# A change to a kernel

A Trainium2 kernel in raw Bass. Each change is traced through the code before it is run; then its result is given, and at the end why.

## The inputs

From the reference program:

~~~python
kernel_name = 'mk_dlrm_tower_d1_rec_r8_455df3'
~~~

The reference program's inputs, by name, type and shape:

~~~text
dense_ctx: float32 [2048, 16]
ids: int32 [2048, 27]
tbl_0: float32 [1000, 128]
tbl_1: float32 [1250, 128]
tbl_2: float32 [125000, 128]
tbl_3: float32 [1250, 128]
tbl_4: float32 [1250, 128]
tbl_5: float32 [1000, 128]
tbl_6: float32 [12500, 128]
tbl_7: float32 [12500, 128]
tbl_8: float32 [1000, 128]
tbl_9: float32 [1250, 128]
tbl_10: float32 [1250, 128]
tbl_11: float32 [12500, 128]
tbl_12: float32 [1000, 128]
tbl_13: float32 [1250, 128]
tbl_14: float32 [1000, 128]
tbl_15: float32 [1000, 128]
tbl_16: float32 [1250, 128]
tbl_17: float32 [1000, 128]
tbl_18: float32 [1250, 128]
tbl_19: float32 [12500, 128]
tbl_20: float32 [1250, 128]
tbl_21: float32 [1000, 128]
tbl_22: float32 [12500, 128]
tbl_23: float32 [12500, 128]
tbl_24: float32 [12500, 128]
tbl_25: float32 [12500, 128]
tbl_26: float32 [1250, 128]
W_top1: float32 [367, 512]
b_top1: float32 [512]
W_top2: float32 [512, 256]
b_top2: float32 [256]
W_top3: float32 [256, 1]
~~~

## The kernel

This version passes the check below.

~~~python
import concourse.bass as bass
from concourse import mybir
from contextlib import ExitStack
P = 128
BATCH = 2048
NF = 27
ST = 4
NS = BATCH // (ST * P)
TABLE_ROWS = [1000, 1250, 125000, 1250, 1250, 1000, 12500, 12500, 1000, 1250, 1250, 12500, 1000, 1250, 1000, 1000,
              1250, 1000, 1250, 12500, 1250, 1000, 12500, 12500, 12500, 12500, 1250]
HOT = [f for f in range(NF) if TABLE_ROWS[f] == 1000] + [26, 20]
HALF = 18
COLD = [f for f in range(NF) if f not in HOT and f != HALF] + [HALF]
SLOTS = COLD + HOT
NH, NC = len(HOT), len(COLD)
TABLES = HOT + [HALF]
NT = len(TABLES)
CR = 125
CHUNKS = [TABLE_ROWS[f] // CR for f in TABLES]
FROM = [sum(CHUNKS[:h]) for h in range(NT + 1)]
NCH = FROM[NH]
NX = CHUNKS[NH]
CH = max(CHUNKS)
KINDS = sorted(set(CHUNKS))
CR0 = 112
NDIST = (NF - 1) // 2
JC = 9
KC = NF // JC
KP = JC * NDIST
ND = 16
D0 = P - KP
D1 = ND - D0
KROWS = [P, KP + D1 + 1, KP]
H1, H2 = 512, 256
M1, M2 = H1 // P, H2 // P
SC = P // 2
WN = 2 * NF
SG = 32
BS = 8
NB_DOT = SG // BS
RP = NF - 1
SR = NF * RP + 1 + NDIST
TG = 4
NG = -(-NC // TG)
BACK = 3
NGX = (NC - 1) // TG
PART_ROWS = [TG * BACK, NC - 1 - TG * BACK]
ROWS_IN = [0, 1, 2, 0]
NI = 4
NO = 4
NB = 4
PLACE = [h % NB for h in range(NH)] + [3]
BEFORE = [max([g for g in range(h) if PLACE[g] == PLACE[h]], default=-1) for h in range(NT)]
LAG1 = 2
LAG2 = 3
STORED = 16 * (4 + 2)
assert ST == 4 and LAG1 < LAG2 < ST and NCH % NO == 0 and NH % 2 == 0 and NX == 10 and NGX == BACK + 1 == NG - 1
def pair_rows():
    rows = []
    for j in range(NF):
        for d in range(1, NDIST + 1):
            if j + d < NF:
                of = j, j + d
            elif j < NF - 1:
                of = j + 1, j + d - RP
            else:
                of = 0, NDIST + d
            a, b = SLOTS[of[0]], SLOTS[of[1]]
            hi, lo = max(a, b), min(a, b)
            rows.append(hi * (hi - 1) // 2 + lo)
    return rows
def dlrm_tower(nc, x):
    fp32, f32r, i32 = mybir.dt.float32, mybir.dt.float32r, mybir.dt.int32
    ALU = mybir.AluOpType
    ACT = mybir.ActivationFunctionType
    with ExitStack() as ctx:
        def sb(name, shape, dt=fp32):
            return ctx.enter_context(nc.sbuf_tensor(name, shape, dt))
        def ps(name, shape):
            return ctx.enter_context(nc.psum_tensor(name, shape, fp32))
        def sem(name):
            return ctx.enter_context(nc.semaphore(name))
        eT = sb("eT", [P, 2, P // 2, NF + NH, 2])
        table_hi = sb("table_hi", [CR, FROM[NT], P], f32r)
        table_lo = sb("table_lo", [CR, FROM[NT], P], f32r)
        rows = [sb(f"rows{i}", [P, NC, P]) for i in range(max(ROWS_IN) + 1)]
        hot_ids = [sb(f"hot_ids{i}", [P, ST * P], i32) for i in range(NI)]
        half_ids = sb("half_ids", [P, ST * P], i32)
        onehot = sb("onehot", [CR, NO, ST * P], f32r)
        row_number = sb("row_number", [P, len(KINDS), CH])
        cold_ids = sb("cold_ids", [P, NS * ST, NC], i32)
        ident = sb("ident", [P, P])
        dots = [sb(f"dots{i}", [P, WN, SG]) for i in range(2)]
        zT = [sb(f"zT{i}", [P, KC, P]) for i in range(2)]
        w1 = sb("w1", [P, KC, H1])
        w2 = sb("w2", [P, M1, H2])
        w3 = sb("w3", [P, M2])
        b2 = sb("b2", [P, M2])
        h1 = sb("h1", [P, M1, P])
        h2 = sb("h2", [P, M2, P])
        results = sb("results", [1, 2, P])
        y = [results[:, i, :] for i in range(2)]
        places = [dots[0][0:CR, :, :].rearrange("p i g -> p (i g)"), dots[1][0:CR, :, :].rearrange("p i g -> p (i g)"),
                  w2[0:CR, :, :].rearrange("p c n -> p (c n)"), w1[0:CR, :, :].rearrange("p c n -> p (c n)")]
        staging = [places[PLACE[h]][:, 0:CHUNKS[h] * P].rearrange("p (c d) -> p c d", d=P) for h in range(NT)]
        scratch = [nc.dram_tensor(f"dots_scratch{i}", (SR, P), fp32, kind="Internal").ap() for i in range(2)]
        ps_hot = [ps(f"ps_hot{i}", [P, ST * P]) for i in range(2)]
        ps_tr = [ps(f"ps_tr{i}", [P, TG, P]) for i in range(2)]
        ps_dot = [ps(f"ps_dot{i}", [P, ST * P]) for i in range(2)]
        ps_h1 = ps("ps_h1", [P, M1, P])
        ps_h2 = ps("ps_h2", [P, 4, P])
        last_h1 = [ps_hot[0][:, 0:P], ps_hot[1][:, 0:P], ps_tr[0][:, 0, :], ps_tr[1][:, 0, :]]
        last_h2 = [ps_dot[0][:, 0:P], ps_h1[:, 0, :]]
        banks = [ps_hot[0], ps_hot[1], ps_dot[0], ps_dot[1]]
        cold_ids_ready = [sem(f"cold_ids_ready{part}") for part in range(2)]
        hot_ids_ready = [sem(f"hot_ids_ready{i}") for i in range(NI)]
        raw_ready = [sem(f"raw_ready{h}") for h in range(NT)]
        first_ready = [sem(f"first_ready{part}") for part in range(2)]
        w1_ready = sem("w1_ready")
        w2_ready = sem("w2_ready")
        w3_ready = sem("w3_ready")
        b2_ready = sem("b2_ready")
        dense_ready = [sem(f"dense_ready{i}") for i in range(2)]
        row_number_ready = sem("row_number_ready")
        ident_zero = sem("ident_zero")
        ident_ready = sem("ident_ready")
        cleared = sem("cleared")
        hi_ready = sem("hi_ready")
        lo_ready = sem("lo_ready")
        onehot_ready = sem("onehot_ready")
        onehot_used = sem("onehot_used")
        half_ids_ready = sem("half_ids_ready")
        half_onehot_ready = sem("half_onehot_ready")
        half_onehot_used = sem("half_onehot_used")
        half_read = sem("half_read")
        hot_read = [sem(f"hot_read{i}") for i in range(2)]
        rows_ready = [[sem(f"rows_ready{t}_{part}") for part in range(2)] for t in range(ST)]
        transposed = [sem(f"transposed{t}") for t in range(ST)]
        tr_read = [sem(f"tr_read{i}") for i in range(2)]
        dot_done = sem("dot_done")
        dot_read = [sem(f"dot_read{i}") for i in range(2)]
        dots_stored = [sem(f"dots_stored{i}") for i in range(2)]
        z_ready = [sem(f"z_ready{i}") for i in range(2)]
        l1_done = sem("l1_done")
        h1_ready = sem("h1_ready")
        l2_done = sem("l2_done")
        h2_ready = sem("h2_ready")
        l3_done = sem("l3_done")
        l1_part_done = sem("l1_part_done")
        h1_part_ready = [sem(f"h1_part_ready{i}") for i in range(2)]
        l2_part_done = sem("l2_part_done")
        h2_part_ready = sem("h2_part_ready")
        y_ready = sem("y_ready")
        y_stored = [sem(f"y_stored{i}") for i in range(2)]
        z_last = [sem(f"z_last{c}") for c in range(KC)]
        sync_waited = sem("sync_waited")
        block = ctx.enter_context(nc.Block())
        def tile(n, t):
            return ST * n + t
        def uses(n, t):
            return (ST // 2) * n + t // 2
        def column0(t):
            return NH * (t // 2)
        def bank_reads(n, t, k):
            return 2 * tile(n, t) + k // 2
        def copy_products(copy, i, k):
            of = banks[k][:, 0:BS * WN].rearrange("p (g w) -> p w g", w=WN)
            return copy(dots[i][:, :, BS * k:BS * k + BS], of)
        def landed(n, part, final):
            return 16 * (PART_ROWS[part] * (n + 1) + (final and part == 1))
        def groups(final):
            return NG if final else NGX
        def tr_pair(t, g, final):
            return (groups(final) * t + g) % 2
        def bank_uses(n, t, g, final):
            return (NGX * ST // 2) * n + (groups(final) * t + g) // 2
        def banks_through(n, t, pair, final):
            return (NGX * ST // 2) * n + (groups(final) * (t + 1) + 1 - pair) // 2
        def hot_uses(n, h):
            return (NH // 2) * n + h // 2
        def ids_uses(n, h):
            return len(range(h % NI, NH, NI)) * n + h // NI
        def chunks(h):
            return range(FROM[h], FROM[h + 1])
        def parts(h):
            return 2 if h == 0 else 1
        def part_of(h, part):
            size = CHUNKS[h] // parts(h)
            return size * part, size * (part + 1)
        def splits(h, part=1):
            return part + 1 if h == 0 else h + 2
        def in_table(table, h, part):
            a, b = part_of(h, part)
            return table[:, FROM[h] + a:FROM[h] + b]
        def halves(n, c):
            return NX * (2 * n + c)
        def behind(n, t, lag):
            return (n, t - lag) if t >= lag else (n - 1, ST + t - lag)
        LAST = [(NS - 1, t) for t in range(ST)]
        def group(g):
            return range(TG * g, min(TG * g + TG, NC))
        def load_table(engine, h, part=0):
            a, b = part_of(h, part)
            of = x["hot"][h].rearrange("(p c) d -> p c d", p=CR)
            for at in (slice(0, CR0), slice(CR0, CR)):
                engine.dma_start(staging[h][at, a:b], of[at, a:b])\
                      .then_inc(raw_ready[h] if h else first_ready[part], 16)
        def store_dots(engine, i, groups):
            for s in groups:
                c, b = s // 2, s % 2
                at = SC * c + b
                to = scratch[i][1:1 + NF * RP, SG * s:SG * s + SG].rearrange("(j i) g -> j i g", i=RP)
                engine.dma_start(to, dots[i][at:at + WN - 1:2, NF * b + 1:NF * b + NF, :]).then_inc(dots_stored[i], 16)
        def store_first(engine, i, b):
            to = scratch[i][1 + NF * RP:SR, :].rearrange("i (c b g) -> c b i g", b=2, g=SG)[:, b]
            engine.dma_start(to, dots[i][b:b + SC + 1:SC, NF * b + NF - NDIST:NF * b + NF, :])\
                  .then_inc(dots_stored[i], 16)
        def load_pairs(engine, i, c, signal):
            pairs = bass.AP(scratch[i].tensor, (JC * c * (RP + 1) + 1) * P, [[(RP + 1) * P, JC], [P, NDIST], [1, P]])
            engine.dma_start(zT[i][0:KP, c, :], pairs).then_inc(signal, 16)
        @block.sync
        def _(sp):
            def wait(signal, count):
                sp.wait_ge(signal, count)
                sp.sem_inc(sync_waited, 1)
            def load_hot_ids(n, h):
                ids = x["hot_ids"][h:h + 1, bass.ds(n * (ST * P), ST * P)].rearrange("a s -> (a s)")
                sp.dma_start(hot_ids[h % NI][:, :], ids.partition_broadcast(P))\
                  .then_inc(hot_ids_ready[h % NI], 16)
            def load_half_ids(n):
                ids = x["hot_ids"][NH:NH + 1, bass.ds(n * (ST * P), ST * P)].rearrange("a s -> (a s)")
                sp.dma_start(half_ids[:, :], ids.partition_broadcast(P)).then_inc(half_ids_ready, 16)
            def load_weights():
                sp.wait_ge(lo_ready, splits(NH))
                at = 0
                for c in range(KC):
                    k = KROWS[c] - (c == 1)
                    sp.dma_start(w1[0:k, c, :], x["w1"][at:at + k, :]).then_inc(w1_ready, 16)
                    at += k
                bias_row = w1[KROWS[1] - 1:KROWS[1], 1, :]
                sp.dma_start(bias_row, x["b1"].rearrange("(a n) -> a n", a=1)).then_inc(w1_ready, 16)
                with nc.allow_non_contiguous_dma(reason="256 weights onto the partitions, once"):
                    sp.dma_start(w3[:, :], x["w3"].rearrange("(m p) o -> p (m o)", p=P)).then_inc(w3_ready, 16)
                    sp.dma_start(b2[:, :], x["b2"].rearrange("(m p) -> p m", p=P)).then_inc(b2_ready, 16)
                sp.dma_start(w2[:, :, :], x["w2"].rearrange("(c p) n -> p c n", p=P)).then_inc(w2_ready, 16)
                sp.wait_ge(cleared, 2)
            def supertile(n, first=False, final=False):
                for h in range(NI, NH):
                    if first:
                        sp.wait_ge(lo_ready, splits(BEFORE[h]))
                        load_table(sp, h)
                    wait(onehot_ready, NCH * n + FROM[h - NI + 1])
                    load_hot_ids(n, h)
                if first:
                    sp.wait_ge(lo_ready, splits(BEFORE[NH]))
                    load_table(sp, NH)
                    load_weights()
                if not final:
                    wait(onehot_ready, NCH * (n + 1))
                for t in range(ST):
                    i = t % 2
                    end = final and t == ST - 1
                    samples = bass.ds(tile(n, t) * P, P)
                    wait(z_ready[i], 16 * KC * uses(n, t))
                    wait(dot_read[0], 2 * tile(n, t) + 2)
                    wait(dot_read[1], 2 * tile(n, t) + 2)
                    store_dots(sp, i, range(2) if end else range(4))
                    for b in range(1 if end else 2):
                        store_first(sp, i, b)
                    if not (first and t == 0):
                        wait(l1_done, tile(n, t) - 1)
                    sp.dma_start(zT[i][KP:P, 0, :], x["dense"][0:D0, samples]).then_inc(dense_ready[i], 16)
                    sp.dma_start(zT[i][KP:KP + D1, 1, :], x["dense"][D0:ND, samples]).then_inc(dense_ready[i], 16)
                    if not final:
                        load_hot_ids(n + 1, t)
                    if not final and t == 2:
                        wait(half_onehot_ready, halves(n, 2))
                        load_half_ids(n + 1)
                    wait(dots_stored[i], STORED * (uses(n, t) + 1))
                    for c in range(KC):
                        if not end:
                            load_pairs(sp, i, c, z_ready[i])
                        elif c != 1:
                            load_pairs(sp, i, c, z_last[c])
            sp.dma_start(cold_ids[:, 0:ST, :], x["cold_ids"][:, 0:ST, :]).then_inc(cold_ids_ready[0], 16)
            load_hot_ids(0, 0)
            load_table(sp, 0, 1)
            load_hot_ids(0, 1)
            load_table(sp, 2)
            load_hot_ids(0, 2)
            load_hot_ids(0, 3)
            load_half_ids(0)
            sp.dma_start(cold_ids[:, ST:, :], x["cold_ids"][:, ST:, :]).then_inc(cold_ids_ready[1], 16)
            supertile(0, first=True)
            with sp.Fori(1, NS - 1) as n:
                supertile(n)
            supertile(NS - 1, final=True)
            for i in range(2):
                sp.wait_ge(y_stored[i], 16 * (ST // 2) * NS)
                sp.wait_ge(dots_stored[i], STORED * (ST // 2) * NS)
        @block.gpsimd
        def _(pool):
            pool.iota(row_number[:, 0, :], pattern=[[1, CH]], base=0, channel_multiplier=KINDS[0],
                      allow_small_or_imprecise_dtypes=True).then_inc(row_number_ready, 1)
            pool.iota(row_number[:, 1, :], pattern=[[1, CH]], base=0, channel_multiplier=KINDS[1],
                      allow_small_or_imprecise_dtypes=True).then_inc(row_number_ready, 1)
            pool.memset(ident[:, :], 0.0).then_inc(ident_zero, 1)
            pool.wait_ge(ident_zero, 1)
            pool.affine_select(out=ident[:, :], in_=ident[:, :], compare_op=ALU.not_equal, fill=1.0, base=0,
                               pattern=[[-1, P]], channel_multiplier=1).then_inc(ident_ready, 1)
            for k in range(NS * ST):
                n, t = k // ST, k % ST
                if k in (0, ST):
                    pool.wait_ge(cold_ids_ready[k // ST], 16)
                final = n == NS - 1
                n0, t0 = max([(m, u) for m in range(NS) for u in range(ST) if ROWS_IN[u] == ROWS_IN[t] and (m, u) < (n, t)],
                             default=(-1, 0))
                for f in range(NC if final else NC - 1):
                    g = f // TG
                    if f % TG == 0 and n0 >= 0 and g < groups(n0 == NS - 1):
                        pool.wait_ge(transposed[t0], NGX * n0 + g + 1)
                    pool.indirect_dma_start(
                        out=rows[ROWS_IN[t]][:, f, :], out_offset=None, in_=x["cold"][f][:, :],
                        in_offset=bass.IndirectOffsetOnAxis(ap=cold_ids[:, k, f:f + 1], axis=0),
                    ).then_inc(rows_ready[t][g // BACK], 16)
        @block.vector
        def _(dve):
            def split_low(h, part=0):
                a, b = part_of(h, part)
                dve.wait_ge(hi_ready, splits(h, part))
                dve.tensor_tensor(in_table(table_lo, h, part), staging[h][:, a:b], in_table(table_hi, h, part),
                                  ALU.subtract).then_inc(lo_ready, 1)
            def half_onehots(n, c, pairs):
                dve.wait_ge(half_ids_ready, 16 * (n + 1))
                for j in pairs:
                    if c == 0 and j < NO:
                        dve.wait_ge(onehot_used, NCH * n + NCH - NO + j + 1)
                    elif j >= NO:
                        dve.wait_ge(half_onehot_used, halves(n, c) + 2 * (j - NO + 1))
                    elif j == 0:
                        dve.wait_ge(half_onehot_used, halves(n, c))
                    for b in range(2):
                        k = 2 * j + b
                        row = row_number[0:CR, KINDS.index(CHUNKS[NH]), k:k + 1]
                        dve.tensor_scalar(onehot[:, j % NO, 2 * P * b:2 * P * b + 2 * P],
                                          half_ids[0:CR, 2 * P * c:2 * P * c + 2 * P], row, None, ALU.is_equal)\
                           .then_inc(half_onehot_ready, 1)
            def supertile(n, first=False, final=False):
                if not first:
                    dve.wait_ge(half_onehot_used, halves(n, 0))
                for h in range(NH):
                    if first:
                        split_low(h)
                    dve.wait_ge(hot_ids_ready[h % NI], 16 * (ids_uses(n, h) + 1))
                    for c in chunks(h):
                        if first and h == 0 and c == part_of(0, 1)[0]:
                            split_low(0, 1)
                        if not (first and c < NO):
                            dve.wait_ge(onehot_used, NCH * n + c - NO + 1)
                        k = c - FROM[h]
                        row = row_number[0:CR, KINDS.index(CHUNKS[h]), k:k + 1]
                        dve.tensor_scalar(onehot[:, c % NO, :], hot_ids[h % NI][0:CR, :], row, None,
                                          ALU.is_equal).then_inc(onehot_ready, 1)
                if first:
                    split_low(NH)
                if not final:
                    half_onehots(n, 0, range(NX // 2))
                for t in range(ST):
                    i = t % 2
                    for g in range(groups(final)):
                        if tr_pair(t, g, final) == 1:
                            f = group(g)
                            dve.wait_ge(transposed[t], NGX * n + g + 1)
                            if not (first and t == 0):
                                dve.wait_ge(dot_done, NB_DOT * (tile(n, t) - 1))
                            at = column0(t) + f[0]
                            dve.tensor_copy(eT[:, i, :, at:at + len(f), :],
                                            ps_tr[1][:, 0:len(f), :].rearrange("d f (q b) -> d q f b", b=2))\
                               .then_inc(tr_read[1], 1)
                    if not final and t == 1:
                        half_onehots(n, 1, range(NO))
                    dve.wait_ge(dots_stored[i], STORED * uses(n, t))
                    for k in (0, 2):
                        dve.wait_ge(dot_done, NB_DOT * tile(n, t) + k + 1)
                        copy_products(dve.tensor_copy, i, k).then_inc(dot_read[0], 1)
                    if not final and t == 1:
                        half_onehots(n, 1, range(NO, NX // 2))
            for i in range(2):
                dve.memset(zT[i][96:P, 1, :], 1.0).then_inc(cleared, 1)
            for i in range(2):
                dve.memset(ps_dot[i][:, :], 0.0).then_inc(cleared, 1)
            dve.wait_ge(row_number_ready, 2)
            supertile(0, first=True)
            with dve.Fori(1, NS - 1) as n:
                supertile(n)
            supertile(NS - 1, final=True)
            for m in range(2, M1):
                dve.wait_ge(l1_part_done, m + 1)
                dve.tensor_scalar(h1[:, m, :], last_h1[m], 0.0, None, ALU.max).then_inc(h1_part_ready[1], 1)
        @block.scalar
        def _(act):
            def split_high(h, part=0):
                a, b = part_of(h, part)
                act.wait_ge(raw_ready[h] if h else first_ready[part], 32)
                act.copy(in_table(table_hi, h, part), staging[h][:, a:b]).then_inc(hi_ready, 1)
            def half_out(n, c):
                act.wait_ge(half_onehot_used, halves(n, c) + NX)
                if c:
                    act.wait_ge(dot_done, NB_DOT * (tile(n, 1) + 1))
                at = column0(2 * c) + NC - 1
                act.copy(eT[:, :, :, at, :], ps_hot[0][:, 0:2 * P].rearrange("d (i q b) -> d i q b", i=2, b=2))\
                   .then_inc(half_read, 1)
            def hidden1(n, t):
                act.wait_ge(l1_done, tile(n, t) + 1)
                act.activation(h1[:, :, :], ps_h1[:, :, :], ACT.Relu).then_inc(h1_ready, 1)
            def hidden2(n, t):
                act.wait_ge(l2_done, tile(n, t) + 1)
                for m in range(M2):
                    act.activation(h2[:, m, :], ps_h2[:, m, :], ACT.Relu, bias=b2[:, m:m + 1]).then_inc(h2_ready, 1)
            def output(n, t, ending=False):
                act.wait_ge(l3_done, tile(n, t) + 1)
                if ending:
                    act.wait_ge(y_stored[t % 2], 16 * uses(n, t))
                elif not (isinstance(n, int) and tile(n, t) == 0):
                    before = behind(n, t, 1)
                    act.wait_ge(y_stored[before[1] % 2], 16 * (uses(*before) + 1))
                act.copy(y[t % 2], ps_h2[0:1, M2, :]).then_inc(y_ready, 1)
            def store_y(n, t):
                act.wait_ge(y_ready, tile(n, t) + 1)
                act.dma_start(x["y"][bass.ds(tile(n, t) * P, P), :].rearrange("s o -> o s"), y[t % 2])\
                   .then_inc(y_stored[t % 2], 16)
            def products_out(n, t):
                i = t % 2
                act.wait_ge(dots_stored[i], STORED * uses(n, t))
                for k in (1, 3):
                    act.wait_ge(dot_done, NB_DOT * tile(n, t) + k + 1)
                    copy_products(act.copy, i, k).then_inc(dot_read[1], 1)
            def transposed_out(n, t, g, first):
                f = group(g)
                act.wait_ge(transposed[t], NGX * n + g + 1)
                if not (first and t == 0):
                    act.wait_ge(dot_done, NB_DOT * (tile(n, t) - 1))
                at = column0(t) + f[0]
                act.copy(eT[:, t % 2, :, at:at + len(f), :],
                         ps_tr[0][:, 0:len(f), :].rearrange("d f (q b) -> d q f b", b=2)).then_inc(tr_read[0], 1)
            def supertile(n, first=False, final=False):
                if not first:
                    act.wait_ge(dot_done, NB_DOT * ST * n)
                for h in range(NH):
                    act.wait_ge(onehot_used, NCH * n + FROM[h + 1])
                    act.copy(eT[:, :, :, NC + h:NC + h + NH + 1:NH, :],
                             ps_hot[h % 2][:, :].rearrange("d (a i q b) -> d i q a b", a=2, i=2, b=2))\
                       .then_inc(hot_read[h % 2], 1)
                    if first and h + NB < NH:
                        split_high(h + NB)
                    if first and h == BEFORE[NH]:
                        split_high(NH)
                if not final:
                    half_out(n, 0)
                for t in range(ST):
                    end = final and t == ST - 1
                    own = [g for g in range(groups(final)) if tr_pair(t, g, final) == 0]
                    for g in own:
                        if not (end and g >= BACK):
                            transposed_out(n, t, g, first)
                    if first and t == LAG2:
                        act.wait_ge(b2_ready, 16)
                    if not (first and t < LAG2):
                        hidden2(*behind(n, t, LAG2))
                    if not (first and t < LAG1):
                        hidden1(*behind(n, t, LAG1))
                    for g in own:
                        if end and g >= BACK:
                            transposed_out(n, t, g, first)
                    if not (first and t < LAG2):
                        output(*behind(n, t, LAG2))
                    products_out(n, t)
                    if not final and t == 1:
                        half_out(n, 1)
                    if not (first and t < LAG2):
                        store_y(*behind(n, t, LAG2))
            load_table(act, 0, 0)
            load_table(act, 1)
            load_table(act, 3)
            split_high(0, 0)
            split_high(0, 1)
            for h in range(1, NB):
                split_high(h)
            supertile(0, first=True)
            with act.Fori(1, NS - 1) as n:
                supertile(n)
            supertile(NS - 1, final=True)
            act.wait_ge(dot_read[0], 2 * ST * NS)
            act.wait_ge(dot_read[1], 2 * ST * NS)
            act.wait_ge(z_ready[1], 16 * KC * uses(*LAST[ST - 1]))
            store_dots(act, 1, range(2, 4))
            store_first(act, 1, 1)
            hidden2(*LAST[1])
            hidden1(*LAST[2])
            output(*LAST[1])
            store_y(*LAST[1])
            act.wait_ge(dots_stored[1], STORED * (uses(*LAST[3]) + 1))
            load_pairs(act, 1, 1, z_last[1])
            hidden2(*LAST[2])
            output(*LAST[2], ending=True)
            store_y(*LAST[2])
            for m in range(2):
                act.wait_ge(l1_part_done, m + 1)
                act.activation(h1[:, m, :], last_h1[m], ACT.Relu).then_inc(h1_part_ready[0], 1)
            for m in range(M2):
                act.wait_ge(l2_part_done, m + 1)
                act.activation(h2[:, m, :], last_h2[m], ACT.Relu, bias=b2[:, m:m + 1]).then_inc(h2_part_ready, 1)
            output(*LAST[3], ending=True)
            store_y(*LAST[3])
        @block.tensor
        def _(pe):
            def lookups(n, first):
                for h in range(NH):
                    if first:
                        pe.wait_ge(lo_ready, splits(h, 0))
                    pe.wait_ge(hot_read[h % 2], hot_uses(n, h))
                    if h < 2 and not first:
                        pe.wait_ge(dot_read[h], bank_reads(n, 0, h) - 1)
                    for c in chunks(h):
                        if first and h == 0 and c == part_of(0, 1)[0]:
                            pe.wait_ge(lo_ready, splits(0, 1))
                        pe.wait_ge(onehot_ready, NCH * n + c + 1)
                        pe.matmul(ps_hot[h % 2][:, :], table_hi[:, c, :], onehot[:, c % NO, :],
                                  start=(c == FROM[h]), stop=False)
                        pe.matmul(ps_hot[h % 2][:, :], table_lo[:, c, :], onehot[:, c % NO, :],
                                  start=False, stop=(c == FROM[h + 1] - 1)).then_inc(onehot_used, 1)
            def half_lookup(n, c, first):
                if c == 0:
                    pe.wait_ge(hot_read[0], hot_uses(n, NH))
                    if first:
                        pe.wait_ge(lo_ready, splits(NH))
                else:
                    pe.wait_ge(dot_read[0], 2 * tile(n, 1) + 1)
                for k in range(NX):
                    j, b = k // 2, k % 2
                    pe.wait_ge(half_onehot_ready, halves(n, c) + k + 1)
                    of = onehot[:, j % NO, 2 * P * b:2 * P * b + 2 * P]
                    pe.matmul(ps_hot[0][:, 0:2 * P], table_hi[:, FROM[NH] + k, :], of, start=(k == 0), stop=False)
                    pe.matmul(ps_hot[0][:, 0:2 * P], table_lo[:, FROM[NH] + k, :], of, start=False, stop=(k == NX - 1))\
                      .then_inc(half_onehot_used, 1)
            def transposes(n, t, g, final):
                if g in (0, BACK):
                    part = g // BACK
                    pe.wait_ge(rows_ready[t][part], landed(n, part, final))
                pair = tr_pair(t, g, final)
                pe.wait_ge(tr_read[pair], bank_uses(n, t, g, final))
                for f in group(g):
                    last = pe.transpose(ps_tr[pair][:, f - TG * g, :], rows[ROWS_IN[t]][:, f, :], ident[:, :])
                last.then_inc(transposed[t], 1)
            def products(n, t, q, first, final):
                if q == 0:
                    for pair in range(2):
                        pe.wait_ge(tr_read[pair], banks_through(n, t, pair, final))
                        pe.wait_ge(hot_read[pair], hot_uses(n + 1, pair))
                    if not final:
                        pe.wait_ge(half_read, 2 * n + t // 2 + 1)
                if first and t == 0 and q == 1:
                    pe.wait_ge(cleared, 4)
                for k in (2 * q, 2 * q + 1):
                    if not (first and t == 0):
                        pe.wait_ge(dot_read[k % 2], bank_reads(n, t, k) - 1)
                    for g in range(BS):
                        for c in range(2):
                            e = eT[:, t % 2, SG * c + BS * k + g, column0(t):column0(t) + NF, :]
                            last = pe.matmul(banks[k][SC * c:SC * c + WN, WN * g:WN * g + WN],
                                             e.rearrange("d a b -> d (a b)"), e.rearrange("d a b -> d b a"),
                                             start=True, stop=True)
                    last.then_inc(dot_done, 1)
            def layer1(n, t, m):
                i = t % 2
                if m == 0:
                    pe.wait_ge(dense_ready[i], 32 * (uses(n, t) + 1))
                    pe.wait_ge(z_ready[i], 16 * KC * (uses(n, t) + 1))
                    pe.wait_ge(h1_ready, tile(n, t))
                for c in range(KC):
                    k = KROWS[c]
                    last = pe.matmul(ps_h1[:, m, :], w1[0:k, c, m * P:(m + 1) * P], zT[i][0:k, c, :],
                                     start=(c == 0), stop=(c == KC - 1))
                if m == M1 - 1:
                    last.then_inc(l1_done, 1)
            def last_layer1():
                pe.wait_ge(dense_ready[1], 32 * (uses(*LAST[3]) + 1))
                for c in range(KC):
                    pe.wait_ge(z_last[c], 16)
                    k = KROWS[c]
                    for m in range(M1):
                        of = pe.matmul(last_h1[m], w1[0:k, c, m * P:(m + 1) * P], zT[1][0:k, c, :],
                                       start=(c == 0), stop=(c == KC - 1))
                        if c == KC - 1:
                            of.then_inc(l1_part_done, 1)
            def layer2(n, t):
                pe.wait_ge(h1_ready, tile(n, t) + 1)
                pe.wait_ge(y_ready, tile(n, t))
                for m in range(M2):
                    for c in range(M1):
                        last = pe.matmul(ps_h2[:, m, :], w2[:, c, m * P:(m + 1) * P], h1[:, c, :],
                                         start=(c == 0), stop=(c == M1 - 1))
                last.then_inc(l2_done, 1)
            def last_layer2():
                for m in range(M2):
                    for at, c in enumerate((0, 2, 1, 3)):
                        if m == 0:
                            pe.wait_ge(h1_part_ready[c // 2], c % 2 + 1)
                        of = pe.matmul(last_h2[m], w2[:, c, m * P:(m + 1) * P], h1[:, c, :],
                                       start=(at == 0), stop=(at == M1 - 1))
                    of.then_inc(l2_part_done, 1)
            def layer3(n, t, parts=False):
                if not parts:
                    pe.wait_ge(h2_ready, M2 * (tile(n, t) + 1))
                else:
                    pe.wait_ge(y_ready, tile(n, t))
                for m in range(M2):
                    if parts:
                        pe.wait_ge(h2_part_ready, m + 1)
                    last = pe.matmul(ps_h2[0:1, M2, :], w3[:, m:m + 1], h2[:, m, :],
                                     start=(m == 0), stop=(m == M2 - 1))
                last.then_inc(l3_done, 1)
            def supertile(n, first=False, final=False):
                lookups(n, first)
                if not final:
                    half_lookup(n, 0, first)
                for t in range(ST):
                    end = final and t == ST - 1
                    for g in range(groups(final)):
                        if end and g == BACK:
                            for m in range(BACK - 1, M1):
                                layer1(*behind(n, t, LAG1), m)
                            layer2(*behind(n, t, LAG2))
                        elif g and not (first and t <= LAG1 or end and g > BACK):
                            layer1(*behind(n, t, LAG1), g - 1)
                        transposes(n, t, g, final)
                    if not final and not (first and t <= LAG1):
                        layer1(*behind(n, t, LAG1), M1 - 1)
                    if not (first and t < LAG2 or end):
                        layer2(*behind(n, t, LAG2))
                    if end:
                        layer3(*behind(n, t, LAG2))
                    products(n, t, 0, first, final)
                    if first and t == LAG1:
                        pe.wait_ge(w1_ready, 16 * (KC + 1))
                        pe.wait_ge(w2_ready, 16)
                        pe.wait_ge(w3_ready, 16)
                        for m in range(M1):
                            layer1(n, 0, m)
                    if not (first and t < LAG2 or end):
                        layer3(*behind(n, t, LAG2))
                    products(n, t, 1, first, final)
                    if not final and t == 1:
                        half_lookup(n, 1, first)
            pe.wait_ge(ident_ready, 1)
            supertile(0, first=True)
            for n in range(1, NS - 1):
                supertile(n)
            supertile(NS - 1, final=True)
            layer2(*LAST[1])
            for m in range(M1):
                layer1(*LAST[2], m)
            layer3(*LAST[1])
            layer2(*LAST[2])
            layer3(*LAST[2])
            last_layer1()
            last_layer2()
            layer3(*LAST[3], parts=True)
def kernel(**inputs):
    import numpy as np
    import concourse.bacc as bacc
    from concourse.bass_utils import run_bass_kernel_spmd
    nc = bacc.Bacc("TRN2", target_bir_lowering=False, num_devices=1)
    ids = np.asarray(inputs["ids"]).reshape(NS * ST, 2, 2, SG, NF).transpose(0, 1, 3, 2, 4).reshape(BATCH, NF)
    w1 = np.ascontiguousarray(inputs["W_top1"])
    npairs = NF * NDIST
    order = pair_rows()
    w1_rows = (order[0:KP] + list(range(npairs, npairs + D0)) + order[KP:2 * KP]
               + list(range(npairs + D0, npairs + ND)) + order[2 * KP:])
    arrays = {
        "cold_ids": np.ascontiguousarray(ids[:, COLD].reshape(NS * ST, P, NC).transpose(1, 0, 2)),
        "hot_ids": np.ascontiguousarray(ids[:, TABLES].T),
        "dense": np.ascontiguousarray(np.asarray(inputs["dense_ctx"]).T),
        "w1": np.ascontiguousarray(w1[w1_rows]),
        "b1": np.ascontiguousarray(inputs["b_top1"]),
        "w2": np.ascontiguousarray(inputs["W_top2"]),
        "b2": np.ascontiguousarray(inputs["b_top2"]),
        "w3": np.ascontiguousarray(inputs["W_top3"]),
    }
    for f in range(NF):
        arrays[f"tbl_{f}"] = np.ascontiguousarray(inputs[f"tbl_{f}"])
    x = {name: nc.dram_tensor(f"in_{name}", a.shape, mybir.dt.from_np(a.dtype), kind="ExternalInput").ap()
         for name, a in arrays.items()}
    x["cold"] = [x[f"tbl_{f}"] for f in COLD]
    x["hot"] = [x[f"tbl_{f}"] for f in TABLES]
    x["y"] = nc.dram_tensor("out_y", (BATCH, 1), mybir.dt.float32, kind="ExternalOutput").ap()
    dlrm_tower(nc, x)
    r = run_bass_kernel_spmd(nc, [{f"in_{name}": a for name, a in arrays.items()}], core_ids=[0])
    return r.results[0]["out_y"]
~~~

## The check

Each version is built for the chip and then run in the instruction-level simulator with its race detector on. The run must end, and the outputs must be finite and agree with the reference within bounds. A version can fail by a data race, a semaphore race, a deadlock, NaN or inf, wrong values, a read of memory that it has not written, or a refusal by the build. The simulator fills memory that was never written with NaN and refuses most reads of bytes that still belong to an earlier tile. The race detector takes semaphore waits and drains, with what follows from them, as order. Queue order serves between TensorE's matmuls and transposes, except in the row-tile case below; on another engine it does not order a compute instruction's write after an earlier compute instruction's read, whatever the distance. It also counts as data races, when nothing orders them, two engines on one PSUM bank and 32-partition quadrant, reads included; two matmuls from different row tiles of one tiling mode into one bank and quadrant; and two Pool instructions in which different Q7 cores both read or both write the same 16 partitions, the cores being counted from each operand's start partition. A wait on an engine's compute instruction covers its earlier compute instructions. Most reads of SBUF or PSUM bytes last written under another tensor's name are refused, padding included.

## Change 1, to the kernel above

~~~diff
--- before.py
+++ after.py
@@ -105,10 +105,13 @@
         staging = [places[PLACE[h]][:, 0:CHUNKS[h] * P].rearrange("p (c d) -> p c d", d=P) for h in range(NT)]
         scratch = [nc.dram_tensor(f"dots_scratch{i}", (SR, P), fp32, kind="Internal").ap() for i in range(2)]
         ps_hot = [ps(f"ps_hot{i}", [P, ST * P]) for i in range(2)]
-        ps_tr = [ps(f"ps_tr{i}", [P, TG, P]) for i in range(2)]
-        ps_dot = [ps(f"ps_dot{i}", [P, ST * P]) for i in range(2)]
-        ps_h1 = ps("ps_h1", [P, M1, P])
-        ps_h2 = ps("ps_h2", [P, 4, P])
+        ps_tr_h1 = ps("ps_tr_h1", [P, 3, 4, P])
+        ps_dot_h2 = ps("ps_dot_h2", [P, 3, 4, P])
+        apart = [bank.rearrange("p a c d -> p (a c) d")[0:CR] for bank in (ps_tr_h1, ps_dot_h2)]
+        ps_tr = [ps_tr_h1[:, i] for i in range(2)]
+        ps_dot = [ps_dot_h2[:, i].rearrange("p c d -> p (c d)") for i in range(2)]
+        ps_h1 = ps_tr_h1[:, 2]
+        ps_h2 = ps_dot_h2[:, 2]
         last_h1 = [ps_hot[0][:, 0:P], ps_hot[1][:, 0:P], ps_tr[0][:, 0, :], ps_tr[1][:, 0, :]]
         last_h2 = [ps_dot[0][:, 0:P], ps_h1[:, 0, :]]
         banks = [ps_hot[0], ps_hot[1], ps_dot[0], ps_dot[1]]
@@ -328,7 +331,8 @@
             def split_low(h, part=0):
                 a, b = part_of(h, part)
                 dve.wait_ge(hi_ready, splits(h, part))
-                dve.tensor_tensor(in_table(table_lo, h, part), staging[h][:, a:b], in_table(table_hi, h, part),
+                high = apart[h % 2][:, 0:CHUNKS[h]] if h else in_table(table_hi, h, part)
+                dve.tensor_tensor(in_table(table_lo, h, part), staging[h][:, a:b], high,
                                   ALU.subtract).then_inc(lo_ready, 1)
             def half_onehots(n, c, pairs):
                 dve.wait_ge(half_ids_ready, 16 * (n + 1))
@@ -387,8 +391,6 @@
                         half_onehots(n, 1, range(NO, NX // 2))
             for i in range(2):
                 dve.memset(zT[i][96:P, 1, :], 1.0).then_inc(cleared, 1)
-            for i in range(2):
-                dve.memset(ps_dot[i][:, :], 0.0).then_inc(cleared, 1)
             dve.wait_ge(row_number_ready, 2)
             supertile(0, first=True)
             with dve.Fori(1, NS - 1) as n:
@@ -402,7 +404,12 @@
             def split_high(h, part=0):
                 a, b = part_of(h, part)
                 act.wait_ge(raw_ready[h] if h else first_ready[part], 32)
-                act.copy(in_table(table_hi, h, part), staging[h][:, a:b]).then_inc(hi_ready, 1)
+                high = act.copy(in_table(table_hi, h, part), staging[h][:, a:b])
+                if h:
+                    if h > 2:
+                        act.wait_ge(lo_ready, splits(h - 2))
+                    high = act.copy(apart[h % 2][:, 0:CHUNKS[h]].bitcast(f32r), staging[h])
+                high.then_inc(hi_ready, 1)
             def half_out(n, c):
                 act.wait_ge(half_onehot_used, halves(n, c) + NX)
                 if c:
@@ -559,8 +566,6 @@
                         pe.wait_ge(hot_read[pair], hot_uses(n + 1, pair))
                     if not final:
                         pe.wait_ge(half_read, 2 * n + t // 2 + 1)
-                if first and t == 0 and q == 1:
-                    pe.wait_ge(cleared, 4)
                 for k in (2 * q, 2 * q + 1):
                     if not (first and t == 0):
                         pe.wait_ge(dot_read[k % 2], bank_reads(n, t, k) - 1)
~~~

### Trace

Step 1. The diff, hunk by hunk.
- PSUM declarations: `ps_tr`, `ps_dot`, `ps_h1` and `ps_h2` become views of two tensors, `ps_tr_h1` and `ps_dot_h2`, each `[P, 3, 4, P]`. `apart` holds two views `[CR, 12, P]`.
- `split_low`: for `h >= 1` the third operand is read from `apart[h % 2]` instead of `table_hi`.
- DVE prologue: the two memsets of `ps_dot[i][:, :]`, with two increments of `cleared`, are removed.
- `split_high`: a second ACT copy into `apart[h % 2]`, a wait on `lo_ready` for `h > 2`, and `hi_ready` moved to the last copy.
- `products`: the wait `cleared >= 4` is removed.

Step 2. Space and views. `ps_tr_h1` holds 3*4*128*4 = 6144 bytes per partition, three banks, and `ps_dot_h2` the same. With two banks of `ps_hot` that makes eight, the whole PSUM. `ps_tr_h1[:, i]` is `[P, 4, P]`, one bank. `ps_dot_h2[:, i]` flattened is 512 columns, one bank. `ps_h1` and `ps_h2` are the third bank of each. Every matmul output stays in one bank. CHUNKS is 8 for h = 0..7 and 10 for h = 8, 9, 10, so `apart[...][:, 0:CHUNKS[h]]` fits in 12.

Step 3. Operand rules. The new ACT output is a 4-byte dtype in PSUM, which the Trainium skill's PSUM page allows. The DVE subtract takes one PSUM input, `high`, and one SBUF input, `staging`, so the limit of one PSUM tensor input holds. The values are written through `bitcast(f32r)`, the dtype of `table_hi`, so both copies of the high part should round alike, and lo = raw - hi keeps its meaning. Nothing here is illegal.

Step 4. Does ACT write a bank set while DVE reads it? h=1 writes `apart[1]`, h=2 `apart[0]`, both first uses. h=3 writes `apart[1]` after `lo_ready >= splits(1)` = 3. The increments are two for h=0 and the third for h=1, so the reader of h=1 has finished. A middle trip: h=6 waits for splits(4) = 6. Last: h=10 waits for splits(8) = 10. Meanwhile DVE can only be reading h-1, in the other three banks. The read of h itself waits `hi_ready >= splits(h)`, incremented by the second ACT copy, and a wait on that covers the first. Neither a race nor a bank conflict arises between these two engines.

Step 5. Can the new wait deadlock? The prologue runs `split_high(3)`, needing lo 3. DVE reaches `split_low(1)` after the eight one-hots of h=0, which need `onehot_used` up to 4. PE does those with lo 1 and lo 2 and `hot_read >= 0`, needing nothing more of ACT. In the supertile, after copy h, ACT runs `split_high(h + 4)`, needing split_low(h+2). DVE gets there after the one-hots of h+1, and PE's lookup h+1 needs `hot_read` of h-1, already given. `split_high(h+2)` came earlier on ACT. At h=7, `BEFORE[10]` = 7, ACT runs `split_high(10)`, needing split_low(8), which follows the one-hots of h=7; its table load by SP needs splits(7) = 9. All progress.

Step 6. Is PE held back from the banks used as temporary space? Transposes write `ps_tr` after `lookups` and `half_lookup(0, 0, True)`, which holds `pe.wait_ge(lo_ready, splits(NH))` = 12, the last DVE read of `apart`. Products into `ps_dot` come later still. The removed `cleared` wait therefore leaves no race with the splits. SP's `sp.wait_ge(cleared, 2)` is still met by the two `zT` memsets.

Step 7. What did the removed memsets supply? `products` writes `banks[k][SC * c:SC * c + WN, ...]` with SC = 64 and WN = 54: partitions 0..53 and 64..117. `copy_products` reads `banks[k][:, 0:BS * WN]`, all 128 partitions and columns 0..431. So partitions 54..63 and 118..127 must come from another writer. For k = 0, 1 the lookups write all 128 partitions of `ps_hot`, since `table_hi[:, c, :]` has 128 columns. For k = 2, 3, in `ps_dot`, the memsets wrote them.

Step 8. Do the ACT copies into `apart` replace them? Odd h use `apart[1]`, the view of `ps_dot_h2`. h=1 writes chunks 0..7, 1024 columns, exactly the two `ps_dot` banks, so the columns are complete. The partitions are cut by `[0:CR]` with CR = 125: only 0..124. Partitions 54..63 and 118..124 are covered with finite leftovers of the table, which `store_dots` and `store_first` never send out. Partitions 125, 126 and 127 are not.

Step 9. Does anything else write partitions 125..127 of `ps_dot` before the read? PE output there ends at 117. `last_h2[0]` writes `ps_dot[0][:, 0:P]` only in the epilogue. `ps_h2` is another bank. No remaining memset touches PSUM. A matmul leaves data of inactive partitions alone. So in supertile 0, t=0, DVE's k=2 step, `copy_products(dve.tensor_copy, 0, 2)`, reads three partitions by 432 columns never written; ACT's k=3 copy does the same with `ps_dot[1]`. In `dots` those partitions are not stored: the highest source partition is 64+53 = 117. The output itself would stay finite, yet the read happens on every schedule.

Step 10. Weighing. Ordering, slots and legality of the new path hold. The one fault is certain: the first full-partition copy from `ps_dot[0]` takes in partitions 125..127, which nothing wrote, because `apart` stops at CR = 125 where the memset covered 128. The simulator holds NaN there. The forecast is a refusal of this read as never-written memory; a report phrased as NaN on the way is the nearest alternative, and a pass is possible only if unused NaN in a copy goes unnoticed.

Verdict before the run: it reads memory that it has not written, or goes out of bounds (chance of passing: 5 in 100).

### Result

The version read memory that it had not written, or went out of bounds.

~~~text
RuntimeError: Attempt to read data for psum tensor ps_dot_h2 (id: 4) accessed memory that's partially uninitialized
~~~

## Trying a fix

Steps 8 and 9 found this fault: `ps_dot_h2` in the message is the tensor behind `ps_dot`, partially uninitialized at partitions 125 to 127 because `apart` stops at `CR`. A memset of the last quadrant must return, ordered before ACT's copy for h=1 into the same banks.

~~~diff
--- before.py
+++ after.py
@@ -392,4 +392,6 @@
             for i in range(2):
                 dve.memset(zT[i][96:P, 1, :], 1.0).then_inc(cleared, 1)
+            for i in range(2):
+                dve.memset(ps_dot[i][96:P, :], 0.0).then_inc(cleared, 1)
             dve.wait_ge(row_number_ready, 2)
             supertile(0, first=True)
@@ -407,4 +409,6 @@
                 high = act.copy(in_table(table_hi, h, part), staging[h][:, a:b])
                 if h:
+                    if h == 1:
+                        act.wait_ge(cleared, 4)
                     if h > 2:
                         act.wait_ge(lo_ready, splits(h - 2))
~~~

The memsets supply partitions 125 to 127, and ACT's h=1 copy supplies 0 to 124 over both banks. ACT's `cleared >= 4` orders the two writers; the DVE memsets wait for nothing, so it cannot deadlock. PE's `lo_ready` wait covers them too. SP's wait for 2 still counts the two `zT` memsets first. The remaining risk is a second fault hidden so far, chiefly in the rounding of the bitcast copy. Chance of passing: 88 in 100.

The patched version passed the check.

The pass confirms that the two narrow memsets and ACT's wait together close the read and bring no race or deadlock; neither hunk was tested alone, and the patched version was not run on a chip. It cures the fault, but takes back part of the removed memsets and holds ACT's h=1 PSUM copy for them. The cause's "must return" is too strong: narrowing `copy_products` to partitions 0..117 would also end the read.

## Why change 1 failed

The deciding rule comes from the stated check: a read of PSUM needs a writer for every partition and column it takes in, whether or not the values are used later. Before the change, the full-bank memsets and the `cleared` wait supplied that.

Only the checker objects. By the code, `store_dots` and `store_first` read `dots` no higher than partition 117, so stray values in 125..127 would not reach the result on a chip (not run).

The trace in hindsight. Steps 7 to 9 decided it, and they hold. Recounted, 3*4*128*4 = 6144 bytes, 8*54 = 432 columns, `splits(8)` = 10 and `splits(NH)` = 12 hold too. The failing result left open the rounding in step 3 ("should round alike"), which rested on an expectation. The patched version keeps the `lo_ready` chain, the PSUM staging and the f32r view, adding only the memsets and one ACT wait, so the check accepts them in that form. Step 10's doubt, whether an unused NaN would go unnoticed, is settled: the read itself is refused.

To carry over. When a memset is removed because a new write covers the same memory, check that the writes which remain ahead of each later read cover all its partitions as well as all its columns, even where the extra partitions are never stored.
